# A change to a kernel

A Trainium2 kernel in raw Bass. Each change is traced through the code before it is run; then its result is given, and at the end why.

## The inputs

The reference program's inputs, by name, type and shape:

~~~text
x: float32 [16, 64, 256]
ctx_1024: float32 [16, 1601, 256]
L0_xattn_Wq: float32 [256, 256]
L0_xattn_bq: float32 [256]
L0_xattn_Wk: float32 [256, 256]
L0_xattn_bk: float32 [256]
L0_xattn_Wv: float32 [256, 256]
L0_xattn_bv: float32 [256]
L0_xattn_Wo: float32 [256, 256]
L0_xattn_bo: float32 [256]
L0_attn_wq: float32 [256, 256]
L0_attn_wk: float32 [256, 256]
L0_attn_wv: float32 [256, 256]
L0_attn_wo: float32 [256, 256]
L0_attn_gq: float32 [256]
L0_attn_gk: float32 [256]
L0_attn_gv: float32 [256]
L0_attn_go: float32 [256]
L0_ffn_gate_w: float32 [256, 8]
L0_ffn_w1: float32 [8, 256, 1024]
L0_ffn_b1: float32 [8, 1024]
L0_ffn_w2: float32 [8, 1024, 256]
L0_ffn_b2: float32 [8, 256]
L0_ffn_gamma: float32 [256]
L0_ffn_beta: float32 [256]
~~~

## The kernel

This version passes the check below. Parts that the changes do not touch are left out, as marked.

~~~python
from contextlib import ExitStack
import numpy as np
import concourse.bass as bass
from concourse import mybir
from concourse.alu_op_type import AluOpType as ALU
ACT = mybir.ActivationFunctionType
AX = mybir.AxisListType
F32 = mybir.dt.float32
BF16 = mybir.dt.bfloat16
F16 = mybir.dt.float16
I32 = mybir.dt.int32
P = 128
B, S, D = 16, 64, 256
TOK = B * S
T = TOK // P
KC = D // P
H, HD = 16, 16
HG = P // HD
PAIRS = H // 2
VW = 2 * HD + 2
E, FF, TOPK = 8, 1024, 2
FC = FF // P
TILES = TOPK * T + E - 1
ROW = D + E
LN_EPS, RMS_EPS, Q_EPS = 1e-5, 1e-6, 1e-5
ROUND = 12582912.0
MASKED = -1e30
SCALE = HD ** -0.5
ITEMS = ([("cross", t) for t in range(4)]
         + [item for u in range(4) for item in (("own", u), ("cross", u + 4))]
         + [("own", u) for u in range(4, T)])
LAST = len(ITEMS)
CROSS_AT = [ITEMS.index(("cross", t)) for t in range(T)]
OWN_AT = [ITEMS.index(("own", t)) for t in range(T)]
GAINS_AT = [2, 3, 5, 7, 9, 11, 12, 13]
QUANT_AT = [OWN_AT[u] + (2 if u < 4 else 1) for u in range(T)]
ADD_AT = [q + 1 for q in QUANT_AT]
STEPS = ADD_AT[-1] + 2
EXPERT_AT = [1, 3, 4, 6, 7, 9, 10, 12]
def item(i, kind):
    return ITEMS[i][1] if 0 <= i < LAST and ITEMS[i][0] == kind else None
def at(start, size):
    return slice(start, start + size) if isinstance(start, int) else bass.ds(start, size)
def after(engine, semaphore, count):
    if not (isinstance(count, int) and count <= 0):
        engine.wait_ge(semaphore, count)
class Stages:
    def __init__(self, sem):
        self.tr_done = sem("tr_done")
        self.tr_copied = sem("tr_copied")
        self.q_done = sem("q_done")
        self.k_done = sem("k_done")
        self.v_done = sem("v_done")
# ... lines 54 to 67 left out
    def __init__(self, sem, name):
        self.xn_ready = sem(f"{name}_xn_ready")
        self.ot_done = sem(f"{name}_ot_done")
        self.ot_copied = sem(f"{name}_ot_copied")
        self.out_done = sem(f"{name}_out_done")
        self.x_done = sem(f"{name}_x_done")
        self.stats_done = sem(f"{name}_stats_done")
        self.mv_done = sem(f"{name}_mv_done")
# ... lines 76 to 93 left out
def program(nc, x, ctx_in, xWq, xbq, xWk, xbk, xWv, xbv, xWo, xbo, awq, awk, awv, awo,
# ... lines 95 to 97 left out
    with ExitStack() as stack:
        def sb(name, shape, dt=F32):
            return stack.enter_context(nc.sbuf_tensor(name, shape, dt))
        def bank(name):
            return stack.enter_context(nc.psum_tensor(name, [P, 512], F32))
        def sem(name):
            return stack.enter_context(nc.semaphore(name))
# ... lines 105 to 114 left out
        wtern = sb("wtern", [P, 4, KC, D], BF16)
# ... lines 116 to 125 left out
        ident_bf = sb("ident_bf", [P, P], BF16)
        ones_bf = sb("ones_bf", [P, P], BF16)
        ones = sb("ones", [P, P])
        before = sb("before", [P, P], BF16)
        odd_head = sb("odd_head", [P, 2])
        causal = sb("causal", [P, S], BF16)
# ... lines 132 to 175 left out
        def reuse(*dims):
            n = int(np.prod(dims))
            a = wproj[:].rearrange("p w k d -> p (w k d)")[:, spare[0]:spare[0] + n]
            spare[0] += n
            names = "abc"[:len(dims)]
            return a if len(dims) == 1 else a.rearrange(
                f"p ({' '.join(names)}) -> p {' '.join(names)}", **dict(zip(names, dims)))
# ... lines 183 to 211 left out
        bank_tr, bank_k, bank_v = bank("bank_tr"), bank("bank_k"), bank("bank_v")
        score_banks = stack.enter_context(nc.psum_tensor("score_banks", [P, 2, 512], F32))
        bank_s = [score_banks[:, 0], score_banks[:, 1]]
# ... lines 215 to 217 left out
        cross = Attention(sem, "cross")
        ctx_ready = [sem("ctx_ready0"), sem("ctx_ready1")]
        own = QuantisedAttention(sem, "own")
# ... lines 221 to 228 left out
        wclip_ready, wtr_done, wtr_copied = sem("wclip_ready"), sem("wtr_done"), sem("wtr_copied")
# ... lines 230 to 249 left out
        CONSTS, TABLES, HEADS_MADE = 17, 8, 8
        @block.sync
        def _(sp):
            def load_ctx(t):
                if t >= 2:
                    sp.wait_ge(st.tr_done, CROSS_AT[t - 2] + 1)
                for b in range(2):
                    sp.dma_start(ctx_sb[S * b:S * b + S, t % 2, :],
                                 ctx_in[2 * t + b, 0:S, :]).then_inc(ctx_ready[t % 2], 16)
# ... lines 259 to 287 left out
        def _(pool):
            made = [0]
            def const(ins):
                made[0] += 1
                ins.then_inc(const_ready, 1)
                pool.wait_ge(const_ready, made[0])
            def inverse_root(dst, src, waits, done):
                for s, v in waits:
                    pool.wait_ge(s, v)
                half = neg_half[:, 0, 0:src.shape[-1]] if len(src.shape) == 2 else neg_half[:, :, 0:src.shape[-1]]
                pool.tensor_tensor(dst, src, half, ALU.pow).then_inc(done, 1)
# ... lines 299 to 325 left out
            def table(ins):
                made[1] += 1
                ins.then_inc(tables_ready, 1)
                pool.wait_ge(tables_ready, made[1])
            def tables():
                made.append(0)
                table(pool.memset(ones_bf[:], 1.0))
                table(pool.memset(before[:], 1.0))
                table(pool.affine_select(out=before[:], in_=before[:], compare_op=ALU.is_gt, fill=0.0,
                                         base=0, pattern=[[1, P]], channel_multiplier=-1))
                table(pool.iota(rev[:], pattern=[[-1, E]], base=E, channel_multiplier=0,
                                allow_small_or_imprecise_dtypes=True))
                table(pool.iota(tile_no[:], pattern=[[1, TILES]], base=0, channel_multiplier=0,
                                allow_small_or_imprecise_dtypes=True))
                table(pool.iota(place_no[:], pattern=[[1, P]], base=0, channel_multiplier=0,
                                allow_small_or_imprecise_dtypes=True))
                table(pool.iota(token_1[:], pattern=[[P, T]], base=1, channel_multiplier=1,
                                allow_small_or_imprecise_dtypes=True))
                table(pool.iota(beyond[:], pattern=[[0, 1]], base=TOK + 1, channel_multiplier=1,
                                allow_small_or_imprecise_dtypes=True))
                assert made[1] == TABLES
            def add_bo(t):
                pool.wait_ge(cross.xn_ready, t + 1)
                pool.wait_ge(bo_folded, 1)
                pool.tensor_tensor(x_sb[:, t], x_sb[:, t], bo_row[:], ALU.add).then_inc(bo_added, 1)
            def cross_norm(t):
                pool.wait_ge(st.tr_done, CROSS_AT[t - 1] + 1)
                pool.tensor_scalar(xn[:], x_sb[:, t], mv[:, 0, t, 0:1], rstd[:, 0, t:t + 1],
                                   ALU.subtract, ALU.mult).then_inc(cross.xn_ready, 1)
            def second_root(t):
                pool.wait_ge(cross.mv_done, t + 1)
                pool.tensor_scalar(ve[:, 1, t:t + 1], mv[:, 1, t, 1:2], 1.0 + RMS_EPS, LN_EPS * RMS_EPS,
                                   ALU.mult, ALU.add).then_inc(ln1_ve, 1)
                inverse_root(rboth[:, 0, t:t + 1], ve[:, 1, t:t + 1], ((ln1_ve, t + 1),), ln1_r)
            def third_root(u):
                pool.wait_ge(own.mv_done, u + 1)
                pool.tensor_scalar(ve[:, 2, u:u + 1], mv[:, 2, u, 1:2], LN_EPS, None, ALU.add).then_inc(ln2_ve, 1)
                pool.tensor_scalar(ve[:, 3, u:u + 1], mv[:, 2, u, 1:2], 1.0 + LN_EPS, LN_EPS * LN_EPS,
                                   ALU.mult, ALU.add).then_inc(ln2_ve, 1)
                inverse_root(r2[:, :, u:u + 1], ve[:, 2:4, u:u + 1], ((ln2_ve, 2 * u + 2),), ln2_r)
            def own_norm(u):
                pool.wait_ge(ln1_r, u + 1)
                after(pool, own.z_ready, u)
                pool.tensor_scalar(own_xn, x_sb[:, u], mv[:, 1, u, 0:1], rboth[:, 0, u:u + 1],
                                   ALU.subtract, ALU.mult).then_inc(own.xn_ready, 1)
            def own_gains(u):
                pool.wait_ge(own.xn_ready, u + 1)
                after(pool, own.ints_ready, u)
                pool.tensor_tensor(z[:], own_xn.unsqueeze(1).to_broadcast([P, 3, D]), g_row[:, 0:3],
                                   ALU.mult).then_inc(own.z_ready, 1)
            def own_round(u):
                pool.wait_ge(own.qscale_ready, u + 1)
                for n in range(3):
                    last = pool.tensor_scalar(z[:, n], z[:, n], arecip[:, n:n + 1], ROUND, ALU.mult, ALU.add)
                last.then_inc(own.rounded, 1)
            def own_dequant(u):
                pool.wait_ge(both1, 1)
                pool.wait_ge(own.amax_ready, 2 * u + 2)
                if u >= 2:
                    pool.wait_ge(st.exp_done, 2 * OWN_AT[u - 2] + 2)
                    pool.wait_ge(own.k_ready, u - 1)
                    pool.wait_ge(st.vbd_ready, OWN_AT[u - 2] + 1)
                pool.tensor_tensor(deq[:, u % 2], amax[:], wfac[:], ALU.mult).then_inc(own.deq_ready, 1)
            def step(i):
                if (t := item(i, "cross")) is not None:
                    add_bo(t)
                if (t := item(i + 2, "cross")) is not None and t >= 4:
                    cross_norm(t)
                if (t := item(i - 2, "cross")) is not None:
                    second_root(t)
                if i in GAINS_AT:
                    own_norm(GAINS_AT.index(i))
                    own_gains(GAINS_AT.index(i))
                if (u := item(i - 1, "own")) is not None:
                    inverse_root(small[:, u % 2, 1:2], small[:, u % 2, 0:1], ((own.sumsq_ready, u + 1),), own.orms_ready)
                if (u := item(i + 2, "own")) is not None:
                    own_round(u)
                    own_dequant(u)
                if i - 1 in ADD_AT:
                    third_root(ADD_AT.index(i - 1))
            step(0)
            step(1)
            tables()
            for i in range(2, STEPS):
                step(i)
            def gather(j):
                par = j % 2
                if j >= 2:
                    pool.wait_ge(e_tr_done, j - 1)
                    pool.wait_ge(meta_ready, j - 1)
                pool.indirect_dma_start(xg[:, par, :], None, rows,
                                        bass.IndirectOffsetOnAxis(ap=source_i[:, j:j + 1], axis=0),
                                        compute_op=ALU.bypass).then_inc(xg_ready[par], 16)
            pool.wait_ge(tile_eq_ready, 1)
            for k in range(TOPK):
                last = pool.tensor_tensor(tile_oh[:, k * T:(k + 1) * T, :], tile_eq[:, k * T:(k + 1) * T, :],
                                          token_1[:].unsqueeze(2).to_broadcast([P, T, TILES]), ALU.mult)
                last.then_inc(tile_tokens_ready, 1)
            pool.wait_ge(source_ready, 1)
# ... lines 425 to 439 left out
        def _(pe):
            def transpose(dst, src, idt):
                return pe.transpose(dst, src, idt)
            put = {"probs0": 0, "probs1": 0, "cross_ot": 0, "own_ot": 0, "cross_out": 0, "own_out": 0}
            def bank_p0_read():
                after(pe, st.pt_copied[0], put["probs0"])
                after(pe, cross.ot_copied, put["cross_ot"])
                after(pe, own.ot_copied, put["own_ot"])
            def bank_p1_read():
                after(pe, st.pt_copied[1], put["probs1"])
                after(pe, cross.x_done, put["cross_out"])
                after(pe, own.x_done, put["own_out"])
            def cross_front(t, i):
                pe.wait_ge(cross.xn_ready, t + 1)
                pe.wait_ge(ctx_ready[t % 2], 32 * (t // 2 + 1))
                after(pe, st.tr_copied, i)
                for k in range(KC):
                    transpose(bank_tr[:, k * P:(k + 1) * P], xn[:, k * P:(k + 1) * P], ident[:])
                for k in range(KC):
                    last = transpose(bank_tr[:, (KC + k) * P:(KC + k + 1) * P],
                                     ctx_sb[:, t % 2, k * P:(k + 1) * P], ident[:])
                last.then_inc(st.tr_done, 1)
            def cross_queries_keys(i):
                pe.wait_ge(st.tr_copied, i + 1)
                after(pe, st.vbd_ready, i)
                after(pe, st.q_ready, i)
                after(pe, st.kb_ready, 2 * i)
                for w, (dst, done) in enumerate(((bank_v[:, D:2 * D], st.q_done), (bank_k[:, 0:D], st.k_done))):
                    for f in range(KC):
                        for k in range(KC):
                            last = pe.matmul(dst[:, f * P:(f + 1) * P], wproj[:, w, k, f * P:(f + 1) * P],
                                             xcT[:, (2 * w + k) * P:(2 * w + k + 1) * P],
                                             start=(k == 0), stop=(k == KC - 1))
                    last.then_inc(done, 1)
            def cross_values(i):
                pe.wait_ge(st.q_ready, i + 1)
                for k in range(KC):
                    last = pe.matmul(bank_v[:, 0:D], xcT[:, (2 + k) * P:(3 + k) * P], wproj[:, 2, k, :],
                                     start=(k == 0), stop=(k == KC - 1))
                last.then_inc(st.v_done, 1)
            def own_front(u, i):
                pe.wait_ge(own.ints_ready, u + 1)
                after(pe, st.tr_copied, i)
                after(pe, st.kb_ready, 2 * i)
                tr = bank_tr[:, :].bitcast(BF16)
                for n in range(3):
                    for k in range(KC):
                        c = KC * n + k
                        last = transpose(tr[:, c * P:(c + 1) * P], zi[:, n, k * P:(k + 1) * P], ident_bf[:])
                last.then_inc(st.tr_done, 1)
# ... lines 490 to 503 left out
            def own_values(i):
                pe.wait_ge(st.q_ready, i + 1)
                for k in range(KC):
                    last = pe.matmul(bank_v[:, 0:D], ziT[:, 2, k, :], wtern[:, 2, k, :],
                                     start=(k == 0), stop=(k == KC - 1))
                last.then_inc(st.v_done, 1)
            def own_key_transposes(u):
                pe.wait_ge(own.k_ready, u + 1)
                for k in range(KC):
                    last = transpose(bank_tr[:, k * P:(k + 1) * P],
                                     kT.rearrange("p a b -> p (a b)")[:, k * P:(k + 1) * P], ident[:])
                last.then_inc(own.kt_done, 1)
# ... lines 516 to 527 left out
            def scores_first(i):
                after(pe, st.shifted, i)
                for j in range(2):
                    pe.matmul(bank_s[j][:, :], ident_bf[:], causal[:].unsqueeze(1).to_broadcast([P, HG, S]),
                              start=True, stop=False, skip_group_check=True)
                pe.wait_ge(st.q_ready, i + 1)
                pe.wait_ge(st.kb_ready, 2 * i + 2)
                score_products(0)
            def scores_second(i):
                pe.wait_ge(st.scores_half, i + 1)
                score_products(1)
# ... lines 539 to 562 left out
            def cross_out_transposes(i):
                pe.wait_ge(st.o_ready, i + 1)
                bank_p0_read()
                for k in range(KC):
                    last = transpose(bank_p[0][:, k * P:(k + 1) * P], o_sb[:, k * P:(k + 1) * P], ident[:])
                last.then_inc(cross.ot_done, 1)
                put["cross_ot"] += 1
            def cross_out(t):
                pe.wait_ge(cross.ot_copied, t + 1)
                bank_p1_read()
                for k in range(KC):
                    last = pe.matmul(bank_p[1][:, 0:D], oT[:, k, :], wproj[:, 3, k, :],
                                     start=(k == 0), stop=(k == KC - 1))
                last.then_inc(cross.out_done, 1)
                put["cross_out"] += 1
            def own_out_transposes(u):
                pe.wait_ge(own.oints_ready, u + 1)
                bank_p0_read()
                tr = bank_p[0][:, 0:P].bitcast(BF16)
                for k in range(KC):
                    last = transpose(tr[:, k * P:(k + 1) * P], oi[:, k * P:(k + 1) * P], ident_bf[:])
                last.then_inc(own.ot_done, 1)
                put["own_ot"] += 1
            def own_out(u):
                pe.wait_ge(own.ot_copied, u + 1)
                bank_p1_read()
                for k in range(KC):
                    last = pe.matmul(bank_p[1][:, 0:D], oiT[:, k, :], wtern[:, 3, k, :],
                                     start=(k == 0), stop=(k == KC - 1))
                last.then_inc(own.out_done, 1)
                put["own_out"] += 1
            def ternary_transposes(h, bank_):
                pe.wait_ge(wclip_ready, 4 * h + 4)
                dst = bank_[:, :].bitcast(BF16).rearrange("p (w c o) -> p w c o", w=2, c=KC)
                for w in range(2):
                    for oc in range(KC):
                        for cc in range(KC):
                            c = oc * D + cc * P
                            last = transpose(dst[:, w, cc, oc * P:(oc + 1) * P],
                                             wround[:, 2 * h + w, c:c + P], ident_bf[:])
                last.then_inc(wtr_done, 1)
            def value_bias():
                pe.wait_ge(bv_spread, 1)
                for k in range(KC):
                    last = pe.matmul(bank_o[:, D:2 * D], bv_wide[:, k, :], wproj[:, 3, k, :],
                                     start=(k == 0), stop=(k == KC - 1))
                last.then_inc(bo_total, 1)
            def weight_sums():
                pe.wait_ge(wabs_ready, 2)
                pe.matmul(bank_o[:, 0:4], ones[:], wabs[:], start=True, stop=True).then_inc(wtot_done, 1)
            def front(i):
                if (t := item(i, "cross")) is not None:
                    cross_front(t, i)
                if (u := item(i, "own")) is not None:
                    own_front(u, i)
            def step(i):
                before_own = item(i + 1, "own") is not None
                adds = ADD_AT.index(i) if i in ADD_AT else None
                if i < LAST:
                    scores_first(i)
                if 1 <= i <= LAST:
                    probs_transposes(i - 1, 0)
                if i < LAST:
                    scores_second(i)
                if before_own:
                    if i == OWN_AT[0] - 1:
                        ternary_transposes(0, bank_k)
                        pe.wait_ge(st.vbd_ready, i + 1)
                        ternary_transposes(1, bank_v)
                    front(i + 1)
                if 1 <= i <= LAST:
                    probs_transposes(i - 1, 1)
                if not before_own:
                    front(i + 1)
                if before_own:
                    if i == OWN_AT[0] - 1:
                        pe.wait_ge(wtr_copied, 2)
                    own_queries_keys(i + 1)
                if adds is not None:
                    own_out_transposes(adds)
                if 1 <= i <= LAST:
                    if i == 1:
                        pe.wait_ge(bo_folded, 1)
                    if i == 2:
                        pe.wait_ge(wscale_ready, 1)
                    values(i - 1)
                if before_own:
                    own_key_transposes(item(i + 1, "own"))
                    own_values(i + 1)
                if item(i + 1, "cross") is not None:
                    cross_queries_keys(i + 1)
                if item(i - 1, "cross") is not None:
                    cross_out_transposes(i - 1)
                if item(i + 1, "cross") is not None:
                    cross_values(i + 1)
                if (t := item(i - 1, "cross")) is not None:
                    cross_out(t)
                if adds is not None:
                    own_out(adds)
# ... lines 662 to 673 left out
            weight_sums()
            for i in range(2, STEPS):
                step(i)
            def logits(r):
                for par in range(2):
# ... lines 679 to 681 left out
                    for k in range(KC):
                        last = transpose((bank_tr, bank_v)[par][:, k * P:(k + 1) * P],
                                         z[:, par, k * P:(k + 1) * P], ident[:])
                    last.then_inc(gtr_done, 1)
                for par in range(2):
                    t = 2 * r + par
                    pe.wait_ge(gtr_copied, t + 1)
                    for k in range(KC):
                        last = pe.matmul(bank_k[:, at(t * E, E)], (oT, qT)[par][:, k, :], gate_sb[:, k, :],
                                         start=(k == 0), stop=(k == KC - 1))
                    last.then_inc(logit_done, 1)
# ... lines 693 to 698 left out
            n = T * E
            pe.matmul(bank_k[:, 0:n], before[:], flat, start=True, stop=False, skip_group_check=True)
            for s in range(1, T):
                pe.matmul(bank_k[:, s * E:n], ones_bf[:], flat[:, 0:n - s * E],
                          start=False, stop=(s == T - 1), skip_group_check=True)
            for t in range(T):
                last = pe.matmul(bank_k[:, n:n + E], ones_bf[:], flat[:, t * E:(t + 1) * E],
                                 start=False, stop=(t == T - 1), skip_group_check=True)
            last.then_inc(rank_done, 1)
            pe.wait_ge(tile_tokens_ready, TOPK)
            for n in range(TOPK * T):
                if n % 4 == 0:
                    pe.wait_ge(places_ready, n // 4 + 1)
                last = pe.matmul(bank_v[:, 0:TILES], place_oh[:, n, :], tile_oh[:, n, :],
                                 start=(n == 0), stop=(n == TOPK * T - 1))
            last.then_inc(inverse_done, 1)
            pe.wait_ge(tile_ready, 1)
            pe.wait_ge(w_ready, 16 * 16)
            def rows_transposed(j, par, round_):
                pe.wait_ge(xg_ready[par], 16 * (round_ + 1))
                after(pe, e_tr_copied, j)
                for k in range(KC):
                    last = transpose(bank_tr[:, k * P:(k + 1) * P], xg[:, par, k * P:(k + 1) * P], ident[:])
                last.then_inc(e_tr_done, 1)
            def up(j):
                e = pe.value_load(tile_e[0:1, at(j, 1)], min_val=0, max_val=E - 1)
                pe.wait_ge(e_tr_copied, j + 1)
                after(pe, h_ready, 2 * j)
                for half in range(2):
                    for k in range(KC):
                        last = pe.matmul(bank_s[half][:, :], xgT[:, k, :],
                                         w1_sb[:, at(e, 1), k, half * 512:(half + 1) * 512].rearrange("p e f -> p (e f)"),
                                         start=(k == 0), stop=(k == KC - 1))
                    last.then_inc(up_done, 1)
            def hidden(j):
                for g in range(2):
                    pe.wait_ge(h_ready, 2 * j + g + 1)
                    after(pe, gelu_done, 2 * j)
                    for c in range(4):
                        last = transpose(bank_p[g][:, c * P:(c + 1) * P],
                                         h_sb[:, (4 * g + c) * P:(4 * g + c + 1) * P], ident[:])
                    last.then_inc(ht_done[g], 1)
            def down(j):
                e = pe.value_load(tile_e[0:1, at(j, 1)], min_val=0, max_val=E - 1)
                after(pe, y_sum, j)
                for c in range(FC):
                    if c % 4 == 0:
                        pe.wait_ge(gelu_done, 2 * j + c // 4 + 1)
                    last = pe.matmul(bank_o[:, 0:D], gT[:, c, :],
                                     w2_sb[:, at(e, 1), c, :].rearrange("p e d -> p (e d)"),
                                     start=(c == 0), stop=(c == FC - 1))
                last.then_inc(down_done, 1)
            rows_transposed(0, 0, 0)
            up(0)
            rows_transposed(1, 1, 0)
            def two_tiles(r, more=True):
                for par in range(2):
                    j = 2 * r + par
                    hidden(j)
                    up(j + 1)
                    if more or par == 0:
                        rows_transposed(j + 2, par, r + 1)
                    down(j)
# ... lines 762 to 768 left out
        def _(dve):
            def tile_of(buf, t):
                return buf[:, at(t, 1), :].rearrange("p a d -> p (a d)")
            def norm_stats(a_sem, b_sem, count, src, dst):
                dve.bn_stats(stats[:], src).then_inc(a_sem, 1)
                dve.wait_ge(a_sem, count)
                return dve.bn_aggr(dst, stats[:]).then_inc(b_sem, 1)
            def cross_norm(t):
                dve.wait_ge(x_rstd, min(t + 1, 2) if t < 3 else 3)
                if t >= 1:
                    dve.wait_ge(st.tr_done, CROSS_AT[t - 1] + 1)
                dve.tensor_scalar(xn[:], x_sb[:, t], mv[:, 0, t, 0:1], rstd[:, 0, t:t + 1],
                                  ALU.subtract, ALU.mult).then_inc(cross.xn_ready, 1)
            def cross_keys(i):
                dve.wait_ge(st.k_done, i + 1)
                after(dve, st.scores_done, 2 * i)
                for odd in range(2):
                    dve.scalar_tensor_tensor(kb[:, :, odd, :], bank_k[:, 0:D].rearrange("p (k s) -> p k s", k=KC),
                                             odd_head[:, odd:odd + 1], bk_par[:, :, odd:odd + 1].to_broadcast([P, KC, P]),
                                             ALU.mult, ALU.add).then_inc(st.kb_ready, 1)
            def shift(i):
                dve.wait_ge(st.scores_done, 2 * i + 2)
                s = score_banks[:, :, :].rearrange("p j (h s) -> p (j h) s", s=S)
                dve.tensor_reduce(rmax[:], s, AX.X, ALU.max).then_inc(st.max_done, 1)
                dve.wait_ge(st.max_done, i + 1)
                for g in range(2):
                    after(dve, st.pt_done[g], i)
                dve.tensor_tensor(probs[:], s, rmax[:].unsqueeze(2).to_broadcast([P, H, S]),
                                  ALU.subtract).then_inc(st.shifted, 1)
            def normalise(i):
                o = bank_o[:, 0:PAIRS * VW].rearrange("p (c w) -> p c w", w=VW)
                dve.wait_ge(st.pv_done, i + 1)
                dve.reciprocal(rinv[:], o[:, :, 2 * HD:]).then_inc(st.rinv_ready, 1)
                dve.wait_ge(st.rinv_ready, i + 1)
                if (t := item(i, "cross")) is not None:
                    after(dve, cross.ot_done, t)
                    dst = o_sb[:]
                else:
                    dst = own_o[:]
                dve.tensor_tensor(dst.rearrange("p (c o d) -> p c o d", o=2, d=HD),
                                  o[:, :, 0:2 * HD].rearrange("p c (o d) -> p c o d", d=HD),
                                  rinv[:].unsqueeze(3).to_broadcast([P, PAIRS, 2, HD]),
                                  ALU.mult).then_inc(st.o_ready, 1)
            def moments(a, t, n):
                dve.wait_ge(a.x_done, t + 1)
                dve.bn_stats(stats[:], x_sb[:, t]).then_inc(a.stats_done, 1)
                dve.wait_ge(a.stats_done, t + 1)
                dve.bn_aggr(mv[:, n, t, :], stats[:]).then_inc(a.mv_done, 1)
                dve.wait_ge(a.mv_done, t + 1)
            def cross_residual(t):
                dve.wait_ge(bo_added, t + 1)
                dve.wait_ge(cross.out_done, t + 1)
                dve.tensor_tensor(x_sb[:, t], bank_p[1][:, 0:D], x_sb[:, t], ALU.add).then_inc(cross.x_done, 1)
# ... lines 822 to 828 left out
            def first_stats(lo, hi, loaded):
                dve.wait_ge(loaded, 16)
                for t in range(lo, hi):
                    norm_stats(x_stats, x_stats, 2 * t + 1, x_sb[:, t, :], mv[:, 0, t, :])
                    dve.wait_ge(x_stats, 2 * t + 2)
                dve.tensor_scalar(ve[:, 0, lo:hi], mv[:, 0, lo:hi, 1], LN_EPS, None, ALU.add).then_inc(x_ve, 1)
            dve.wait_ge(bias_ready, 1)
            dve.wait_ge(const_ready, HEADS_MADE)
            dve.tensor_tensor(bk_par[:], bk_col.unsqueeze(2).to_broadcast([P, KC, 2]),
                              odd_head[:].unsqueeze(1).to_broadcast([P, KC, 2]), ALU.mult).then_inc(bias_ready, 1)
            first_stats(1, 3, second_ready)
            dve.wait_ge(bias_ready, 2)
            cross_keys(0)
            cross_norm(1)
            dve.tensor_copy(bv_wide, bv_col.unsqueeze(2).to_broadcast([P, KC, P])).then_inc(bv_spread, 1)
            def ternary_sums(h):
                dve.wait_ge(raw_ready, 64)
                dve.tensor_reduce(wabs[:, 2 * h:2 * h + 2], wraw[:, 2 * h:2 * h + 2].rearrange("p w k d -> p w (k d)"),
                                  AX.X, ALU.add, apply_absolute_value=True).then_inc(wabs_ready, 1)
            def ternary_scales():
                dve.wait_ge(wtot_done, 1)
                dve.tensor_scalar(wscale[:], bank_o[:, 0:4], 1.0 / (D * D), Q_EPS, ALU.mult, ALU.max).then_inc(wscale_ready, 1)
                dve.wait_ge(wscale_ready, 1)
                dve.reciprocal(wrecip[:], wscale[:]).then_inc(wscale_ready, 1)
                dve.tensor_tensor(qk_scale[:], wscale[:, 0:1], wscale[:, 1:2], ALU.mult).then_inc(wscale_ready, 1)
            def fold_bv():
                dve.wait_ge(rows_ready, 16 * 8)
                dve.wait_ge(bo_total, 1)
                dve.tensor_tensor(bo_row[:], bank_o[:, D:2 * D], bo_row[:], ALU.add).then_inc(bo_folded, 1)
            def ternary_clip(w):
                dve.wait_ge(wrounded, w + 1)
                v = wraw[:, w].rearrange("p k d -> p (k d)")
                dve.tensor_scalar(v, v, -ROUND, -1.0, ALU.add, ALU.max).then_inc(wclip_ready, 1)
                dve.wait_ge(wclip_ready, 2 * w + 1)
                dve.tensor_scalar(wround[:, w], v, 1.0, None, ALU.min).then_inc(wclip_ready, 1)
            def ternary_columns(h, bank_):
                dve.wait_ge(wtr_done, h + 1)
                dve.tensor_copy(wtern[:, 2 * h:2 * h + 2].rearrange("p w k d -> p (w k d)"),
                                bank_[:, :].bitcast(BF16)).then_inc(wtr_copied, 1)
            def own_factors():
                dve.wait_ge(wscale_ready, 3)
                dve.tensor_scalar(wfac[:, 0:1], qk_scale[:], SCALE, None, ALU.mult)
                dve.memset(wfac[:, 1:2], 1.0)
                dve.tensor_copy(wfac[:, 2:3], wscale[:, 2:3]).then_inc(both1, 1)
                dve.wait_ge(both1, 1)
            def own_scales(u):
                dve.wait_ge(own.z_ready, u + 1)
                after(dve, own.deq_ready, u)
                dve.tensor_reduce(amax[:], z[:], AX.X, ALU.max, apply_absolute_value=True).then_inc(own.amax_ready, 1)
                dve.wait_ge(own.amax_ready, 2 * u + 1)
                dve.tensor_scalar(amax[:], amax[:], Q_EPS, 1.0 / 127, ALU.max, ALU.mult).then_inc(own.amax_ready, 1)
                dve.wait_ge(own.amax_ready, 2 * u + 2)
                after(dve, own.rounded, u)
                dve.reciprocal(arecip[:], amax[:]).then_inc(own.qscale_ready, 1)
            def own_ints(u):
                dve.wait_ge(own.rounded, u + 1)
                if u >= 1:
                    dve.wait_ge(st.tr_done, OWN_AT[u - 1] + 1)
                dve.tensor_scalar(zi[:].rearrange("p n d -> p (n d)"), z[:].rearrange("p n d -> p (n d)"),
                                  -ROUND, 127.0, ALU.add, ALU.min).then_inc(own.ints_ready, 1)
            def own_square(u):
                dve.wait_ge(st.o_ready, OWN_AT[u] + 1)
                dve.tensor_tensor_reduce(osq[:], own_o[:], own_o[:], 1.0 / D, RMS_EPS, ALU.mult, ALU.add,
                                         small[:, u % 2, 0:1]).then_inc(own.sumsq_ready, 1)
            def own_out_ints(u):
# ... lines 894 to 898 left out
                dve.tensor_reduce(sm[:, 2:3], own_o[:], AX.X, ALU.max,
                                  apply_absolute_value=True).then_inc(own.omax_ready, 1)
                dve.wait_ge(own.omax_ready, 2 * u + 1)
                dve.tensor_scalar(sm[:, 3:4], sm[:, 2:3], Q_EPS, 1.0 / 127, ALU.max,
                                  ALU.mult).then_inc(own.omax_ready, 1)
                dve.wait_ge(own.omax_ready, 2 * u + 2)
                dve.reciprocal(sm[:, 4:5], sm[:, 3:4]).then_inc(own.oscale_ready, 1)
                dve.tensor_tensor(sm[:, 5:6], sm[:, 3:4], wscale[:, 3:4], ALU.mult)
                dve.wait_ge(own.oscale_ready, u + 1)
                dve.tensor_scalar(osq[:], own_o[:], sm[:, 4:5], ROUND, ALU.mult, ALU.add).then_inc(own.orounded, 1)
                dve.wait_ge(own.orounded, u + 1)
                after(dve, own.ot_done, u)
                dve.tensor_scalar(oi[:], osq[:], -ROUND, 127.0, ALU.add, ALU.min).then_inc(own.oints_ready, 1)
            def own_residual(u):
                dve.wait_ge(own.out_done, u + 1)
                dve.scalar_tensor_tensor(x_sb[:, u], bank_p[1][:, 0:D], small[:, u % 2, 5:6], x_sb[:, u],
                                         ALU.mult, ALU.add).then_inc(own.x_done, 1)
            def step(i):
                t = item(i - 2, "cross")
                added = ADD_AT.index(i - 1) if i - 1 in ADD_AT else None
                if t is not None:
                    cross_residual(t)
                if i == 2:
                    ternary_scales()
                    own_factors()
                if added is not None:
                    own_residual(added)
                if (u := item(i + 1, "own")) is not None:
                    own_ints(u)
                if t in (0, T - 1):
                    moments(cross, t, 1)
                if i == OWN_AT[0] - 1:
                    ternary_clip(2)
                    ternary_clip(3)
                if i < LAST:
                    shift(i)
                if t is not None and t not in (0, T - 1):
                    moments(cross, t, 1)
                if i == OWN_AT[0] - 1:
                    ternary_columns(0, bank_k)
                    ternary_columns(1, bank_v)
                if added is not None:
                    moments(own, added, 2)
                if 1 <= i <= LAST:
                    normalise(i - 1)
                if (u := item(i - 1, "own")) is not None:
                    own_square(u)
                if (u := item(i + 2, "own")) is not None:
                    own_scales(u)
                if item(i + 1, "cross") is not None:
                    cross_keys(i + 1)
                if (t := item(i + 2, "cross")) is not None and t < 4:
                    cross_norm(t)
                if i in QUANT_AT:
                    own_out_ints(QUANT_AT.index(i))
                if i == 0:
                    fold_bv()
                    first_stats(3, T, x_ready)
                if i == 1:
                    ternary_sums(0)
                    ternary_sums(1)
                if i == 2:
                    ternary_clip(0)
                    ternary_clip(1)
            for i in range(STEPS):
                step(i)
            chained = [0]
            def link(ins):
                chained[0] += 1
                ins.then_inc(g_chain, 1)
                dve.wait_ge(g_chain, chained[0])
            def third_factors(n, lo, hi):
                dve.wait_ge(ln2_r, n)
                dve.tensor_scalar(base_f[:, 0, lo:hi], r2[:, 0, lo:hi], 1.0, None, ALU.add)
                dve.scalar_tensor_tensor(base_f[:, 1, lo:hi], mv[:, 2, lo:hi, 0], -1.0, r2[:, 0, lo:hi], ALU.mult,
                                         ALU.mult).then_inc(base_f_ready, 1)
# ... lines 975 to 992 left out
            def wide(a):
                return a.unsqueeze(2).to_broadcast([P, T, E])
            third_factors(T, 0, T)
            lg = bank_k[:, 0:T * E].rearrange("p (t e) -> p t e", e=E)
# ... lines 997 to 1017 left out
            dve.wait_ge(rank_done, 1)
            dve.tensor_scalar(cnt_i[:, 0], bank_k[:, n:n + E], P - 1.0, None, ALU.add).then_inc(c_chain, 1)
            link(dve.tensor_tensor(gm[:, 0:2], gm[:, 0:2],
                                   gm[:, 3].unsqueeze(1).to_broadcast([P, 2, T]), ALU.mult))
# ... lines 1022 to 1046 left out
            N = TOPK * T
# ... lines 1048 to 1064 left out
            def hidden(j):
                for g in range(2):
                    dve.wait_ge(up_done, 2 * j + g + 1)
                    after(dve, ht_done[g], j)
                    dve.tensor_copy(h_sb[:, g * 512:(g + 1) * 512], bank_s[g][:]).then_inc(h_ready, 1)
            def rows_transposed(j):
                dve.wait_ge(e_tr_done, j + 1)
                after(dve, up_done, 2 * j)
                dve.tensor_copy(xgT[:].rearrange("p a b -> p (a b)"), bank_tr[:, 0:D]).then_inc(e_tr_copied, 1)
            def keep_meta(j, par, round_):
                dve.wait_ge(xg_ready[par], 16 * (round_ + 1))
                after(dve, y_ready, j - 1)
                dve.tensor_copy(meta[:, par], xg[:, par, D:ROW]).then_inc(meta_ready, 1)
            def weighted(j, par, round_):
                e = dve.value_load(tile_e[0:1, at(j, 1)], min_val=0, max_val=E - 1)
                after(dve, y_added[par], 16 * round_)
                dve.wait_ge(b2_ready, 16)
                dve.wait_ge(down_done, j + 1)
                dve.tensor_tensor(y_sb[:, par, :], bank_o[:, 0:D],
                                  b2_row[:, at(e, 1), :].rearrange("p a d -> p (a d)"), ALU.add).then_inc(y_sum, 1)
                dve.wait_ge(y_sum, j + 1)
                dve.wait_ge(meta_ready, j + 1)
                dve.tensor_scalar(y_sb[:, par, :], y_sb[:, par, :], meta[:, par, bass.ds(e, 1)], None,
                                  ALU.mult).then_inc(y_ready, 1)
# ... lines 1089 to 1093 left out
            keep_meta(1, 1, 0)
            def two_tiles(r, more=True):
                for par in range(2):
                    j = 2 * r + par
                    hidden(j + 1)
                    if more or par == 0:
                        rows_transposed(j + 2)
                    weighted(j, par, r)
                    if more or par == 0:
                        keep_meta(j + 2, par, r + 1)
# ... lines 1104 to 1109 left out
        def _(act):
            def copy(dst, src):
                return act.activation(dst, src, ACT.Copy)
            def load_expert(e):
                act.dma_start(w1_sb[:, e], w1[e].rearrange("(k p) f -> p k f", p=P)).then_inc(w_ready, 16)
                if e < E - 1:
                    act.dma_start(w2_sb[:, e], w2[e].rearrange("(c p) d -> p c d", p=P)).then_inc(w_ready, 16)
            def exps(i, g):
                act.wait_ge(st.shifted, i + 1)
                u = item(i, "own")
                p = probs[:, HG * g:HG * g + HG, :].rearrange("p h s -> p (h s)")
                act.activation(p, p, ACT.Exp, scale=SCALE if u is None else deq[:, u % 2, 0:1]).then_inc(st.exp_done, 1)
            def cross_front(t, i):
                act.wait_ge(st.tr_done, i + 1)
                if t >= 1:
                    act.wait_ge(st.v_done, CROSS_AT[t - 1] + 1)
                copy(xcT[:], bank_tr[:]).then_inc(st.tr_copied, 1)
            def own_front(u, i):
                act.wait_ge(st.tr_done, i + 1)
                if u >= 1:
                    act.wait_ge(st.v_done, OWN_AT[u - 1] + 1)
                copy(ziT[:].rearrange("p a b c -> p (a b c)"),
                     bank_tr[:, :].bitcast(BF16)[:, 0:3 * D]).then_inc(st.tr_copied, 1)
            def cross_queries(i):
                act.wait_ge(st.q_done, i + 1)
                after(act, st.scores_done, 2 * i)
                for f in range(KC):
                    last = act.activation(qT[:, f, :], bank_v[:, D + f * P:D + (f + 1) * P], ACT.Identity,
                                          bias=bq_col[:, f:f + 1])
                last.then_inc(st.q_ready, 1)
            def own_keys(u, i):
                act.wait_ge(st.k_done, i + 1)
                after(act, own.kt_done, u)
                act.wait_ge(own.deq_ready, u + 1)
                act.activation(kT.rearrange("p a b -> p (a b)"), bank_k[:, 0:D], ACT.Copy,
                               scale=deq[:, u % 2, 1:2]).then_inc(own.k_ready, 1)
            def own_queries(i):
                act.wait_ge(st.q_done, i + 1)
                after(act, st.scores_done, 2 * i)
                copy(qT[:].rearrange("p a b -> p (a b)"), bank_v[:, D:2 * D]).then_inc(st.q_ready, 1)
            def own_key_blocks(u, i):
                act.wait_ge(own.kt_done, u + 1)
                after(act, st.scores_done, 2 * i)
                for odd in range(2):
                    act.activation(kb[:, :, odd, :], bank_tr[:, 0:D].rearrange("p (k s) -> p k s", k=KC), ACT.Copy,
                                   scale=odd_head[:, odd:odd + 1]).then_inc(st.kb_ready, 1)
            def value_blocks(i):
                act.wait_ge(st.v_done, i + 1)
                after(act, st.pv_done, i - 1)
                u = item(i, "own")
                for b in range(2):
                    for odd in range(2):
                        src = bank_v[S * b:S * b + S, 0:D].rearrange("p (c o d) -> p c o d", o=2, d=HD)[:, :, odd, :]
                        dst = v_bd[S * odd:S * odd + S, i % 2, b, :, HD * odd:HD * odd + HD]
                        if u is None:
                            last = copy(dst, src)
                        else:
                            last = act.activation(dst, src, ACT.Copy, scale=deq[S * b:S * b + S, u % 2, 2:3])
                last.then_inc(st.vbd_ready, 1)
            def copy_probs(i, g):
                act.wait_ge(st.pt_done[g], i + 1)
                after(act, st.pv_done, i)
                copy(pT[:, 4 * g:4 * g + 4, :].rearrange("p a b -> p (a b)"), bank_p[g][:]).then_inc(st.pt_copied[g], 1)
            def cross_out(t):
                act.wait_ge(cross.ot_done, t + 1)
                after(act, cross.out_done, t)
                copy(oT[:].rearrange("p a b -> p (a b)"), bank_p[0][:, 0:D]).then_inc(cross.ot_copied, 1)
            def own_out(u):
                act.wait_ge(own.ot_done, u + 1)
                after(act, own.out_done, u)
                copy(oiT[:].rearrange("p a b -> p (a b)"),
                     bank_p[0][:, 0:P].bitcast(BF16)).then_inc(own.ot_copied, 1)
            def ternary_rounds():
                act.wait_ge(wscale_ready, 2)
                for w in range(4):
                    v = wraw[:, w].rearrange("p k d -> p (k d)")
                    act.activation(v, v, ACT.Identity, scale=wrecip[:, w:w + 1], bias=round_col[:]).then_inc(wrounded, 1)
            for n, w in enumerate((xWq, xWk, xWv, xWo)):
                act.dma_start(wproj[:, n], w.rearrange("(k p) o -> p k o", p=P)).then_inc(proj_ready, 16)
            act.wait_ge(const_ready, 3)
            act.activation(warm[:], neg_half[:, 0, 0:1], ACT.Exp)
            cross_front(0, 0)
            act.wait_ge(bias_ready, 2)
            cross_queries(0)
            act.wait_ge(const_ready, CONSTS)
            assert T == E
            def step(i):
                t, u = item(i + 1, "cross"), item(i + 1, "own")
                if item(i, "own") is not None:
                    value_blocks(i)
                if 1 <= i <= LAST:
                    copy_probs(i - 1, 0)
                if u is not None:
                    own_front(u, i + 1)
                if 1 <= i <= LAST:
                    copy_probs(i - 1, 1)
                if t is not None:
                    cross_front(t, i + 1)
                if u is not None:
                    own_keys(u, i + 1)
                    own_queries(i + 1)
                if i < LAST:
                    exps(i, 0)
                if u is not None:
                    own_key_blocks(u, i + 1)
                if i in ADD_AT:
                    own_out(ADD_AT.index(i))
                if i < LAST:
                    exps(i, 1)
                if i in EXPERT_AT:
                    load_expert(EXPERT_AT.index(i))
                if i == 2:
                    ternary_rounds()
                if t is not None:
                    cross_queries(i + 1)
                if (v := item(i - 1, "cross")) is not None:
                    cross_out(v)
                if t is not None:
                    value_blocks(i + 1)
            value_blocks(0)
            for i in range(STEPS):
                step(i)
            def expert_rows(r):
                for par in range(2):
                    t = 2 * r + par
                    act.wait_ge(gtr_done, t + 1)
                    after(act, logit_done, t - 1)
                    copy((oT, qT)[par][:].rearrange("p a b -> p (a b)"),
                         (bank_tr, bank_v)[par][:, 0:D]).then_inc(gtr_copied, 1)
                    copy(xr[:, at(t, 1), 0:D].rearrange("p a d -> p (a d)"), z[:, par]).then_inc(row_copied, 1)
            expert_rows(0)
            with act.Fori(1, T // 2) as r:
# ... lines 1242 to 1246 left out
            def residual_base(t):
                xt = x_sb[:, at(t, 1), :].rearrange("p a d -> p (a d)")
                act.activation(xt, xt, ACT.Identity, scale=base_f[:, 0, at(t, 1)],
                               bias=base_f[:, 1, at(t, 1)]).then_inc(base_ready, 1)
            with act.Fori(0, T) as t:
                residual_base(t)
            def gelus(j):
                e = act.value_load(tile_e[0:1, at(j, 1)], min_val=0, max_val=E - 1)
                after(act, down_done, j)
                for g in range(2):
                    act.wait_ge(ht_done[g], j + 1)
                    for c in range(4):
                        last = act.activation(gT[:, 4 * g + c, :], bank_p[g][:, c * P:(c + 1) * P], ACT.Gelu,
                                              bias=b1_col[:, bass.ds(e * FC + (4 * g + c), 1)])
                    last.then_inc(gelu_done, 1)
# ... lines 1262 to 1265 left out
_INS = ['x', 'ctx_1024', 'L0_xattn_Wq', 'L0_xattn_bq', 'L0_xattn_Wk', 'L0_xattn_bk', 'L0_xattn_Wv', 'L0_xattn_bv',
# ... lines 1267 to 1269 left out
def kernel(**inputs):
# ... lines 1271 to 1274 left out
    for name in _INS:
        a = np.ascontiguousarray(inputs[name])
        arrays[f"in_{name}"] = a
        args.append(nc.dram_tensor(f"in_{name}", a.shape, mybir.dt.from_np(a.dtype), kind="ExternalInput").ap())
    args.append(nc.dram_tensor("rows", (TOK, ROW), F32, kind="Internal").ap())
    args.append(nc.dram_tensor("out", (B, S, D), F32, kind="ExternalOutput").ap())
# ... lines 1281 to 1284 left out
~~~

## The check

Each version is built for the chip and then run in the instruction-level simulator with its race detector on. The run must end, and the outputs must be finite and agree with the reference within bounds. A version can fail by a data race, a semaphore race, a deadlock, NaN or inf, wrong values, a read of memory that it has not written, or a refusal by the build. The simulator fills memory that was never written with NaN and refuses most reads of bytes that still belong to an earlier tile. The race detector takes semaphore waits and drains, with what follows from them, as order. Queue order serves between TensorE's matmuls and transposes, except in the row-tile case below; on another engine it does not order a compute instruction's write after an earlier compute instruction's read, whatever the distance. It also counts as data races, when nothing orders them, two engines on one PSUM bank and 32-partition quadrant, reads included; two matmuls from different row tiles of one tiling mode into one bank and quadrant; and two Pool instructions in which different Q7 cores both read or both write the same 16 partitions, the cores being counted from each operand's start partition. A wait on an engine's compute instruction covers its earlier compute instructions. Most reads of SBUF or PSUM bytes last written under another tensor's name are refused, padding included.

## Change 1, to the kernel above

~~~diff
--- before.py
+++ after.py
@@ -35,7 +35,9 @@
 GAINS_AT = [2, 3, 5, 7, 9, 11, 12, 13]
 QUANT_AT = [OWN_AT[u] + (2 if u < 4 else 1) for u in range(T)]
 ADD_AT = [q + 1 for q in QUANT_AT]
-STEPS = ADD_AT[-1] + 2
+ADDED_AT = [q + 1 for q in ADD_AT[:4]]
+ADDED_LATE_AT = ADD_AT[4:]
+STEPS = ADD_AT[-1] + 1
 EXPERT_AT = [1, 3, 4, 6, 7, 9, 10, 12]
 def item(i, kind):
     return ITEMS[i][1] if 0 <= i < LAST and ITEMS[i][0] == kind else None
@@ -391,18 +393,23 @@
                     add_bo(t)
                 if (t := item(i + 2, "cross")) is not None and t >= 4:
                     cross_norm(t)
-                if (t := item(i - 2, "cross")) is not None:
+                u = GAINS_AT.index(i) if i in GAINS_AT else None
+                if (t := item(i - 2, "cross")) is not None and t == u:
                     second_root(t)
-                if i in GAINS_AT:
-                    own_norm(GAINS_AT.index(i))
-                    own_gains(GAINS_AT.index(i))
+                if u is not None:
+                    own_norm(u)
+                    own_gains(u)
+                if t is not None and t != u:
+                    second_root(t)
                 if (u := item(i - 1, "own")) is not None:
                     inverse_root(small[:, u % 2, 1:2], small[:, u % 2, 0:1], ((own.sumsq_ready, u + 1),), own.orms_ready)
                 if (u := item(i + 2, "own")) is not None:
                     own_round(u)
                     own_dequant(u)
-                if i - 1 in ADD_AT:
-                    third_root(ADD_AT.index(i - 1))
+                if i in ADDED_AT:
+                    third_root(ADDED_AT.index(i))
+                if i in ADDED_LATE_AT:
+                    third_root(4 + ADDED_LATE_AT.index(i))
             step(0)
             step(1)
             tables()
@@ -712,6 +719,9 @@
                 last = pe.matmul(bank_v[:, 0:TILES], place_oh[:, n, :], tile_oh[:, n, :],
                                  start=(n == 0), stop=(n == TOPK * T - 1))
             last.then_inc(inverse_done, 1)
+            for _ in range(12):
+                pe.matmul(bank_s[0][:, :], ident_bf[:], causal[:].unsqueeze(1).to_broadcast([P, HG, S]),
+                          start=True, stop=True)
             pe.wait_ge(tile_ready, 1)
             pe.wait_ge(w_ready, 16 * 16)
             def rows_transposed(j, par, round_):
@@ -786,10 +796,12 @@
                     dve.scalar_tensor_tensor(kb[:, :, odd, :], bank_k[:, 0:D].rearrange("p (k s) -> p k s", k=KC),
                                              odd_head[:, odd:odd + 1], bk_par[:, :, odd:odd + 1].to_broadcast([P, KC, P]),
                                              ALU.mult, ALU.add).then_inc(st.kb_ready, 1)
-            def shift(i):
+            def maxima(i):
                 dve.wait_ge(st.scores_done, 2 * i + 2)
                 s = score_banks[:, :, :].rearrange("p j (h s) -> p (j h) s", s=S)
                 dve.tensor_reduce(rmax[:], s, AX.X, ALU.max).then_inc(st.max_done, 1)
+            def shift(i):
+                s = score_banks[:, :, :].rearrange("p j (h s) -> p (j h) s", s=S)
                 dve.wait_ge(st.max_done, i + 1)
                 for g in range(2):
                     after(dve, st.pt_done[g], i)
@@ -915,7 +927,8 @@
                                          ALU.mult, ALU.add).then_inc(own.x_done, 1)
             def step(i):
                 t = item(i - 2, "cross")
-                added = ADD_AT.index(i - 1) if i - 1 in ADD_AT else None
+                added = ADDED_AT.index(i) if i in ADDED_AT else None
+                late = 4 + ADDED_LATE_AT.index(i) if i in ADDED_LATE_AT else None
                 if t is not None:
                     cross_residual(t)
                 if i == 2:
@@ -931,18 +944,22 @@
                     ternary_clip(2)
                     ternary_clip(3)
                 if i < LAST:
+                    maxima(i)
+                if i == OWN_AT[0] - 1:
+                    ternary_columns(0, bank_k)
+                if i < LAST:
                     shift(i)
                 if t is not None and t not in (0, T - 1):
                     moments(cross, t, 1)
-                if i == OWN_AT[0] - 1:
-                    ternary_columns(0, bank_k)
-                    ternary_columns(1, bank_v)
                 if added is not None:
                     moments(own, added, 2)
                 if 1 <= i <= LAST:
                     normalise(i - 1)
                 if (u := item(i - 1, "own")) is not None:
                     own_square(u)
+                if late is not None:
+                    own_residual(late)
+                    moments(own, late, 2)
                 if (u := item(i + 2, "own")) is not None:
                     own_scales(u)
                 if item(i + 1, "cross") is not None:
@@ -1179,6 +1196,10 @@
                 after(act, own.out_done, u)
                 copy(oiT[:].rearrange("p a b -> p (a b)"),
                      bank_p[0][:, 0:P].bitcast(BF16)).then_inc(own.ot_copied, 1)
+            def ternary_columns(h, bank_):
+                act.wait_ge(wtr_done, h + 1)
+                copy(wtern[:, 2 * h:2 * h + 2].rearrange("p w k d -> p (w k d)"),
+                     bank_[:, :].bitcast(BF16)).then_inc(wtr_copied, 1)
             def ternary_rounds():
                 act.wait_ge(wscale_ready, 2)
                 for w in range(4):
@@ -1201,6 +1222,8 @@
                     copy_probs(i - 1, 0)
                 if u is not None:
                     own_front(u, i + 1)
+                if i == OWN_AT[0] - 1:
+                    ternary_columns(1, bank_v)
                 if 1 <= i <= LAST:
                     copy_probs(i - 1, 1)
                 if t is not None:
~~~

### Trace

1. The hunks in order:
- Constants: `ADDED_AT`, `ADDED_LATE_AT` added, `STEPS` one shorter.
- Pool `step`: `second_root` may follow `own_norm`/`own_gains`; `third_root` moves (ln1_r, ln2_r, rboth, ve, r2).
- PE: 12 matmuls into `bank_s[0]` after `inverse_done`.
- DVE: `shift` split into `maxima` and `shift` (rmax, score_banks).
- DVE `step`: new `added`/`late`; `ternary_columns(0, bank_k)` moves between maxima and shift, `ternary_columns(1, bank_v)` goes away; `own_residual(late)` and its moments follow `own_square`.
- ACT: new `ternary_columns`, called with `(1, bank_v)` between `own_front` and the second `copy_probs`.

2. Constants. ITEMS: cross0-3 at 0-3, then own0=4, cross4=5, own1=6, cross5=7, own2=8, cross6=9, own3=10, cross7=11, own4-7=12-15; LAST=16. QUANT_AT = 6,8,10,12,13,14,15,16. ADD_AT = 7,9,11,13,14,15,16,17. ADDED_AT = 8,10,12,14; ADDED_LATE_AT = 14,15,16,17. STEPS goes from 19 to 18, so steps 0..17 run. Is anything lost at step 18? Formerly only residual, moments and third_root of u=7 ran there. They now run at 17. Each u from 0 to 7 occurs once and in order; step 14 has u=3 (added) and then u=4 (late).

3. Pool roots. `item(i - 2, "cross")` against u: i=2 (0,0), i=3 (1,1), i=4 t=2 alone, i=5 t=3/u=2, i=7 t=4/u=3, i=9 t=5/u=4, i=11 t=6/u=5, i=12 u=6 alone, i=13 t=7/u=7. Can `pool.wait_ge(ln1_r, u + 1)` ask for a root queued later? At i=5 it needs 3, given by second_root(2) at i=4. At i=7 it needs 4, from step 5. At i=12 it needs 7, from step 11. At i=13 it needs 8, but t==u puts the root first. None asks for a later root. When i=5, own_gains(2) waits `ints_ready` 2, from DVE step 5's own_ints(1), which needs `rounded` 2 from Pool step 4. No cycle there. The roots use separate columns of `rboth` and `ve`, and ln1_ve counts stay t+1, so no overlap arises from the swap. If t is None and u is not, the walrus has still bound t, so the later test is sound.

4. DVE late residual, first trip, step 14, u=4. It waits `own.out_done` 5, from PE own_out(4) at the end of PE step 14. What does PE need first? own_out_transposes(4) needs `oints_ready` 5, from DVE own_out_ints(4) at step 13. values(13) has its waits left out; its `pv_done` 14 feeds normalise(13), placed before the residual. own_key_transposes(7) needs k_ready 8: ACT own_keys(7), needing deq_ready 8 from Pool step 13. Its waits there on `exp_done` 28, `k_ready` 6 and `vbd_ready` 14 are met by ACT by its step 13. front(15) needs ints_ready 8, from DVE own_ints(7), earlier in step 14. own_out(4) needs ot_copied 5 from ACT after exps(14,0), which needs shifted 15, also earlier in step 14. `bank_p1_read` asks own.x_done 4, given by own_residual(3) at the head of step 14. Everything needed from DVE stands ahead of the residual.

5. Middle and last late trips. Step 15, u=5: oints_ready 6 comes from own_out_ints(5) in step 14, after the late residual(4); it needs orms_ready 6, and Pool step 14 runs that inverse_root before third_root(4). Does Pool third_root(4) block it? It comes after, so no. Step 16, u=6: normalise(15) and own_square(7) precede. Step 17, u=7: own_out_ints(7) ran at step 16 and its root at Pool step 16; PE own_out(7) and ACT own_out(7) are in step 17. third_root(7) follows mv_done 8. All close.

6. Overwrites around the late residual. It reads `small[:, u % 2, 5:6]`; u=4 is parity 0, rewritten for u=6 at step 15. moments waits `own.x_done`, which covers the read. `stats` is rewritten only after the preceding moments waited mv_done. bank_p[1] is read after out_done 5, and the next PE writer in own_out waits own.x_done 5 through `bank_p1_read`. probs_transposes is left out; `bank_p1_read` exists for it, but its call is not visible.

7. The split of shift. maxima(i) waits scores_done 2i+2 and raises max_done; shift waits max_done i+1 before reading rmax. `s` is defined in both. At i=3 only, ternary_columns(0) lies between. It waits wtr_done 1: PE issues ternary_transposes(0, bank_k) after scores_second(3), needing wclip_ready 4 from DVE step 2. Does PE need shift(3) first? scores_first(3) needs shifted 3 and probs_transposes(2,0) needs exps(2), both older. No cycle is seen.

8. ternary_columns(1) on ACT. PE step 3: transposes of half 0, wait vbd_ready 4 (ACT step 2, value_blocks(3)), half 1 needing wclip_ready 8 (DVE clips 2, 3, before maxima(3)), then front(4). ACT: copy_probs(2,0), own_front(0,4), then wait wtr_done 2. PE raised that before the tr_done ACT just waited for. PE's later probs_transposes(2,1) does not depend on wtr_copied; the `wtr_copied` 2 wait comes after it. So no deadlock follows. Bank conflict: ACT reads bank_v, DVE reads bank_k, and PE rewrites either only after both copies.

9. Semaphore `wtr_copied` now has two raisers. Could a wait be met by either? The only printed wait is 2, the total, so both are required. own_queries_keys is left out. Operands: ACT reads PSUM as bf16 at bank start and writes SBUF `wtern[:, 2:4]`, 2·2·256 = 1024 elements against 1024 in the bank. The Trainium skill's PSUM page allows any dtype on reads; bf16 values -1, 0 and 1 survive a Copy exactly.

10. DVE lost its wtr_done 2 wait. Which later DVE write relied on it? normalise(2) in the same step waits pv_done 3, raised by PE after both ternary halves, so knowledge of PE's reads returns there. Between are shift(3), on its own waits, and moments(1), writing stats and mv. Neither touches wround. Closed on printed names.

11. The 12 matmuls. Operands are those of scores_first: ident_bf, causal broadcast to [P,8,64] = 512 columns, one bank. The last printed reader of score_banks is DVE shift(15); probs follow through shifted 16 to ACT exps to PE, whose logit and rank waits also come later than DVE's step loop. No reader follows before up(0), which writes with start=True in TensorE order; DVE reads after up_done. Open groups: up(0) already starts on that bank without skip_group_check, so state left by the scores admits it. Whether left-out gate lines use `bank_s` or rewrite `causal` cannot be seen.

12. Weighing. No fault is found. The riskiest new access is ACT's read of bank_v into wtern, closed by `act.wait_ge(wtr_done, h + 1)` and `pe.wait_ge(wtr_copied, 2)`. The next riskiest is the same-step late residual, closed by the order in step 4. The forecast is a pass, with residual doubt in left-out lines.

Verdict before the run: it passes the check (chance of passing: 88 in 100).

### Result

The version passed the check.

## Why change 1 passed

A near version deadlocked:

~~~text
DeadlockException: Deadlock detected!
simulate(): machine quiescent with 37 timeline(s) still parked — deadlock:
  Core 0: PL waits for an instruction of its own.
  The program has branches, so an instruction said to be still to come may never run.
  Core 0: PL is stuck at I-198 (EventSemaphore, just before kernel.py:370): ln1_r (Sem178) is 1 and must be >= 2. PL I-206 (TensorTensor, kernel.py:299) would add 1, but comes 5 instructions after this wait, on the same engine; 6 more instructions would add to it.
  Core 0: DVE is stuck at I-3321 (EventSemaphore, just before kernel.py:885): own_z
~~~

From that version to this one (the hunks that bear on the fault; 6 others are left out):

~~~diff
--- before.py
+++ after.py
@@ -393,10 +394,11 @@
                 if (t := item(i + 2, "cross")) is not None and t >= 4:
                     cross_norm(t)
-                if i == GAINS_AT[0]:
-                    second_root(item(i - 2, "cross"))
-                if i in GAINS_AT:
-                    own_norm(GAINS_AT.index(i))
-                    own_gains(GAINS_AT.index(i))
-                if (t := item(i - 2, "cross")) is not None and i != GAINS_AT[0]:
+                u = GAINS_AT.index(i) if i in GAINS_AT else None
+                if (t := item(i - 2, "cross")) is not None and t == u:
+                    second_root(t)
+                if u is not None:
+                    own_norm(u)
+                    own_gains(u)
+                if t is not None and t != u:
                     second_root(t)
                 if (u := item(i - 1, "own")) is not None:
~~~

The easiest place to break is Pool's `own_norm(u)`. It waits `pool.wait_ge(ln1_r, u + 1)`, and only Pool's own `second_root` raises `ln1_r`, so root u must be queued before norm u. The rule comes from the code: a wait on an in-order queue cannot be met by a later instruction of that queue.

With `GAINS_AT = [2, 3, 5, 7, 9, 11, 12, 13]`, `item(i - 2, "cross")` equals u at steps 2, 3 and 13. There `t == u` puts `second_root(t)` first. At steps 5, 7, 9 and 11, t is u + 1, so root u was queued at an earlier step and the new one may follow. Step 12 has no cross item, and root 6 was queued at step 11.

The near version put the root first only when `i == GAINS_AT[0]`, which is step 2. At step 3 it queued `own_norm(1)` before `second_root(1)`. The message shows this: `ln1_r` "is 1 and must be >= 2", and I-206, which would add 1, comes 5 instructions after wait I-198 on the same engine. DVE's stop on own_z is likely a consequence, since `own_gains(1)` sits behind that wait. By its order, step 13 would block in the same way (not run).

The trace in hindsight. The forecast was right. Step 3 decided it: it paired t with u at each gains step and found root u queued in time, with `t==u` covering steps 2, 3 and 13. Step 5's "it needs orms_ready 6" rests on the left-out lines of `own_out_ints`. Step 4 leans on `values`, and step 8 on `probs_transposes`, whose bodies are wholly left out. Step 11 admits doubt about the gate lines. The pass settles, for the simulator, the doubts over bank_p[1], the two raisers of `wtr_copied` and the 12 added matmuls. It settles nothing about the chip.

To carry over. When a producer is moved behind a consumer on the same engine queue, tabulate for every trip the count the consumer waits for and the trip that queues its increment. Test every trip where both carry the same index, not only the first.
